# A change to a kernel

A Trainium2 kernel in raw Bass. Each change is traced through the code before it is run; then its result is given, and at the end why.

## The inputs

From the reference program:

~~~python
kernel_name = 'mk_cond_seq_d4_seqx_r4_9f18e1'
~~~

The reference program's inputs, by name, type and shape:

~~~text
x: float32 [4, 512, 512]
itok_B_17_1546: int32 [4]
itok_B_1_2: int32 [4]
_lenS: int32 [4]
L0_cond_Wq: float32 [512, 512]
L0_cond_Wk: float32 [512, 512]
L0_cond_Wv: float32 [512, 512]
L0_cond_Wp: float32 [512, 512]
L0_cond_bp: float32 [512]
L0_cond_cW1: float32 [512, 2048]
L0_cond_cb1: float32 [2048]
L0_cond_cW2: float32 [2048, 512]
L0_cond_cb2: float32 [512]
L0_cond_mW1: float32 [1024, 2048]
L0_cond_mb1: float32 [2048]
L0_cond_mW2: float32 [2048, 512]
L0_cond_mb2: float32 [512]
L1_cond_W_down: float32 [3, 512, 256]
L1_cond_b_down: float32 [3, 256]
L1_cond_W_up: float32 [3, 256, 512]
L1_cond_b_up: float32 [3, 512]
L1_cond_ln_w: float32 [3, 512]
L1_cond_ln_b: float32 [3, 512]
L2_cond_W_down: float32 [3, 512, 256]
L2_cond_b_down: float32 [3, 256]
L2_cond_W_up: float32 [3, 256, 512]
L2_cond_b_up: float32 [3, 512]
L2_cond_gamma: float32 [3, 512]
L2_cond_beta: float32 [3, 512]
L3_cond_W_down: float32 [3, 512, 256]
L3_cond_b_down: float32 [3, 256]
L3_cond_W_up: float32 [3, 256, 512]
L3_cond_b_up: float32 [3, 512]
L3_cond_gamma: float32 [3, 512]
L3_cond_beta: float32 [3, 512]
~~~

## The kernel

This version passes the check below. Parts that the changes do not touch are left out, as marked.

~~~python
from contextlib import ExitStack
import concourse.bass as bass
from concourse import mybir
F32 = mybir.dt.float32
F32R = mybir.dt.float32r
I32 = mybir.dt.int32
ALU = mybir.AluOpType
ACT = mybir.ActivationFunctionType
AX = mybir.AxisListType
P = 128
B = 4
S = 512
V = 512
# ... lines 14 to 17 left out
DT = V // P
MT = KB // P
HT = H // P
SCALE = V ** -0.5
# ... lines 22 to 26 left out
PSLOT = 3
# ... lines 28 to 30 left out
PAIRS = B // 2
QL = HT // 2
QC = 2
NCHUNK = 2 * QL // QC
NCH = PAIRS * NCHUNK
PROD = 7
# ... lines 37 to 43 stand in the diff
AHEAD = 5
RING = 6
NRAW = 3
# ... lines 47 to 54 left out
def aop_at(ci, q):
    p, l, c = chunk_of(ci)
    j = QC * c + q
    return p * AOP + (PROD * QL + 2 * PROD * j if l else PROD * j)
# ... lines 59 to 61 left out
    j, pos = divmod(r - l * PROD * QL, PROD * (l + 1))
    return (p * NCHUNK + l * (NCHUNK // 2) + j // QC, j % QC) + LAYER_STEPS[l][pos]
def used_after(ci, q, prod):
    return aop_at(ci, q) + LAST_OF[chunk_of(ci)[1]][prod] + 1
# ... lines 66 to 71 left out
def build(nc, wts, xin, bias_in, codes_in, experts_in, up_w, dn_w, wdu_all, pp_all, gb_all,
          bup_all, out):
    ctx = ExitStack()
    with ctx:
        base = -(-nc.sbuf_base // 64) * 64
        def at(name, kib, shape, dt=F32):
            return nc.alloc_sbuf_tensor_at(name, shape, dt, offset=base + int(kib * KiB))
        def sem(name):
            return ctx.enter_context(nc.semaphore(name))
# ... lines 81 to 86 left out
        uT = at("uT", 112, [P, 2, DT, S], F32R)
        v_n = at("v_n", 128, [P, 2, DT, V], F32R)
        pT = at("pT", 144, [P, 2, DT, S], F32R)
        wp_s = at("wp_s", 144, [P, 2, DT, V], F32R)
        wq_raw, wk_raw, wv_raw, wp_raw = (at(f"w{n}_raw", 112 + 8 * i, [P, DT, V]) for i, n in enumerate("qkvp"))
        res = at("res", 160, [P, B, DT, S])
# ... lines 93 to 102 stand in the diff
        g_hl = [at(f"g_hl{i}", 144 + 4 * i, [P, 2, S], F32R) for i in range(GHL)]
        u_t, v_t, w_t = (at(n, k, [P, S]) for n, k in (("u_t", 156), ("v_t", 158), ("w_t", 204)))
# ... lines 105 to 111 stand in the diff
        yf = [at(f"yf{i}", 192 + 2 * i, [P, S]) for i in range(DT)]
        wu = [at(f"wu{i}", 88 + 8 * i, [P, 2, MT, V], F32R) for i in range(2)]
        z = [at("z0", 104, [P, DT, V]), at("z1", 136, [P, DT, V])]
        h_hl = [at(f"h_hl{i}", 112 + 8 * i, [P, 2, MT, S], F32R) for i in range(2)]
# ... lines 116 to 141 left out
        feat_i = at("feat_i", 206.5 + 0.875 + 2 / 32, [P, DT], I32)
# ... lines 143 to 148 stand in the diff
        UP = bank[0:DT]
# ... lines 150 to 155 left out
        def f(ap):
            return ap.bitcast(F32)
# ... lines 158 to 174 left out
        dve_done = sem("dve_done")
# ... lines 176 to 185 left out
        t_sum = [sem(f"operand_sums_ready_{i}") for i in range(4)]
        op_hi = [sem(f"operand_hi_done_{i}") for i in range(4)]
        op_lo = [sem(f"operand_lo_done_{i}") for i in range(4)]
        s_astore = sem("second_pair_operands_stored")
        s_aload = [sem(f"second_pair_operand_landed_{i}") for i in range(PROD)]
# ... lines 191 to 193 left out
        aop_lo = sem("weight_operand_lo_done")
        aop_used = sem("weight_operand_used")
# ... lines 196 to 204 left out
        d_evac = sem("down_bank_added")
        s_xs = [sem(f"x_of_pair_landed_{i}") for i in range(PAIRS)]
        y0_sum = sem("y0_summed")
# ... lines 208 to 213 stand in the diff
        t_bc = [sem(f"unit_rows_landed_{i}") for i in range(2)]
# ... lines 215 to 217 left out
        t_y0hi = sem("y0_hi_done")
        t_y0lo = sem("y0_lo_done")
# ... lines 220 to 242 left out
        LOW, HIGH = 0, DT
        J_G, J_U0, J_VP, J_S0 = (DT * i for i in range(4))
        J_LOOP = 4 * DT
        JV, JPV, JU, JS = (J_LOOP + DT * i for i in (0, 2, 3, 4))
        JPT = JV + DT - 1
        PER = 5 * DT
        J_V3 = J_LOOP + (B - 1) * PER
        J_PT3 = J_V3 + DT - 1
        J_PV3 = J_V3 + 2 * DT
        def act_count(n):
            return n - DT * sum(b * PER + JPV + DT <= n for b in range(B))
        def src_pair(pair, y, n):
            return res[:, 2 * pair + n, 2 * y:2 * y + 2, :]
        def aop_src(n):
            ci, q, prod, part = aop_place(n)
            piece = piece_at(ci, q) + part
# ... lines 259 to 263 left out
        def y_ready(u, d):
            if u < 11:
                return t_yf, u * DT + d + 1
            by_act, by_dve = LAST_BY
# ... lines 268 to 277 stand in the diff
            for k in range(DT):
                for i, w in enumerate((wq_raw, wk_raw)):
                    sp.dma_start(w[:, k, :], wts[2 + i, :, k, :]).then_inc(s_wqk[i][k], 16)
            sp.dma_start(res[:, 0, :, :], xin[0]).then_inc(s_x, 16)
            for i, w in enumerate((wv_raw, wp_raw)):
# ... lines 283 to 314 left out
            def raw_piece(n):
                if n >= NRAW:
                    sp.wait_ge(sums_done, 4 * (n - NRAW) + 4)
                    sp.wait_ge(aop_lo, raw_done(n - NRAW)[0] + 1)
                sp.dma_start(rawp[n % NRAW][:, :, :].rearrange("p a n -> p (a n)"), up_w[n % PPIECE]).then_inc(s_raw[n % NRAW], 16)
            def down_weights(t):
# ... lines 321 to 326 stand in the diff
                p, l, c = chunk_of(ci)
# ... lines 328 to 333 left out
                while ci + 1 < NCH and issued < piece_at(ci + 1, 0) + NRAW and issued < PAIRS * PPIECE:
# ... lines 335 to 354 stand in the diff
                if u >= 2:
# ... lines 356 to 358 left out
            def unit_up(u):
                b = u % B
                if u >= 2:
                    sp.wait_ge(t_up, (u - 1) * DT)
                sp.dma_start(f(wu[u % 2][:, :, :, :]),
                             split_sets[bass.ds(u // B * EXPERTS + ex[b], 1), DT * KB // PC:NPC].rearrange("o c p e n -> p e (o c) n")).then_inc(t_wu[u % 2], 16)
# ... lines 365 to 374 left out
                sp.dma_start(bc[b % 2][:, 1, :], beta_bup[bass.ds(row, 1)].to_broadcast([P, V])).then_inc(t_bc[b % 2], 16)
# ... lines 376 to 393 stand in the diff
            unit_rows(1, 0, 1)
# ... lines 395 to 412 left out
        def _(pe):
# ... lines 414 to 482 left out
            def up_rows_ready(ci, q, prod, part):
                p, l, c = chunk_of(ci)
# ... lines 485 to 491 stand in the diff
                    pe.wait_ge(s_aload[prod], 16)
            def up_quad(ci, q):
                l = chunk_of(ci)[1]
                for pos, (prod, part) in enumerate(LAYER_STEPS[l]):
                    n = aop_at(ci, q) + pos
                    up_bank_free(ci, q, prod, part)
                    up_rows_ready(ci, q, prod, part)
                    pe.wait_ge(aop_lo, n + 1)
                    ops = c_ops if part else a_ops
# ... lines 501 to 507 stand in the diff
                Q = QC * ci + q
# ... lines 509 to 523 left out
            for ci in range(NCH):
# ... lines 525 to 527 left out
            def y0_to_rows(b):
# ... lines 529 to 535 stand in the diff
                    if b == 1:
# ... lines 537 to 543 left out
            def t_down_mm(u, b):
                pe.wait_ge(t_wd[u % 2], 16 * (u // 2 + 1))
                for m in range(MT):
                    if u < 2:
                        pe.wait_ge(d_evac, 8 * (NCH - 1) + DT + u * MT + m + 1)
                    elif u == 2:
                        pe.wait_ge(t_hf, (u - 2) * MT + m + 1)
# ... lines 551 to 558 stand in the diff
                                  lambda e: yT[b][:, e, k, :], k == 0, k == DT - 1)
# ... lines 560 to 609 left out
        def _(act):
            def hi_jobs(n, group, dst, scale=None, after=None, tiles=range(DT)):
                for m in tiles:
                    act.wait_ge(bank_full, n + (m + 1))
                    if scale is None:
                        nc.scalar.copy(dst(m), bank[group + m]).then_inc(act_done, 1)
                    else:
                        nc.scalar.activation(dst(m), bank[group + m], ACT.Identity, scale=scale).then_inc(act_done, 1)
                    if after is not None:
                        after(m)
# ... lines 620 to 632 left out
            def n_s(seq, m):
                return seq * DT + (m + 1)
            def attention_hi(s, i, after_sum=0, after_lo=0):
                if after_sum:
                    act.wait_ge(t_sum[s], after_sum)
                if after_lo:
# ... lines 639 to 645 stand in the diff
                    nc.scalar.copy(w[:, 0, k, :], raw_w[:, k, :]).then_inc(qk_hi, 1)
            x_hi_parts(0)
            hi_jobs(J_G, HIGH, lambda m: g_w[:, 0, m, :])
            for i, (w, raw_w) in enumerate(((wvT, wv_raw), (wp_s, wp_raw))):
                act.wait_ge(s_w[i], 16)
                nc.scalar.copy(w[:, 0, :, :], raw_w[:, :, :]).then_inc(s_whi[i], 1)
# ... lines 652 to 655 left out
            exp_jobs(0, LOW)
            for b in range(B - 1):
                n = b * PER
# ... lines 659 to 685 stand in the diff
                ci, q, prod, part = aop_place(n)
                piece = piece_at(ci, q) + part
                if prod in (P1, P2, P4):
                    act.wait_ge(s_raw[piece % NRAW], 16 * (piece // NRAW + 1))
                else:
                    act.wait_ge(sums_done, 4 * piece + {P5: 1, P6: 2, P7: 3, P3: 4}[prod])
# ... lines 692 to 694 left out
            def gelu(ci, q, what):
                p, l, c = chunk_of(ci)
                Q = QC * ci + q
                row, seq = {C11: (0, 0), C12: (0, 1), C21: (1, 0), C22: (1, 1)}[what]
# ... lines 699 to 722 left out
            def g_hi(ci, d):
                t = DSTEP * ci + d
                k, seq = divmod(d, 2)
                q, row = divmod(k, 2)
                act.wait_ge(gelu_done, 4 * (QC * ci + q) + {(0, 0): C11, (0, 1): C12, (1, 0): C21, (1, 1): C22}[row, seq] + 1)
                if t >= GHL:
# ... lines 729 to 747 stand in the diff
                weight_hi(n)
            for ci in range(NCH):
                p, l, c = chunk_of(ci)
                for q in range(QC):
                    for pos in range(len(LAYER_STEPS[l])):
# ... lines 753 to 755 left out
                        if pos == G12_AT[l] and q == 1:
                            gelu(ci, 0, C12)
                        if pos == G22_AT[l]:
                            gelu(ci, q, C22)
                        if pos == G11_AT[l]:
# ... lines 761 to 781 stand in the diff
                            at_ = PRE_AT[l].index(pos)
# ... lines 783 to 786 left out
                for d in range(DSTEP):
# ... lines 788 to 790 left out
                        g_hi(ci, d + 2)
# ... lines 792 to 808 stand in the diff
                    act.wait_ge(t_nmr, nmr_count(u, i))
                    nc.scalar.activation(z[u % 2][:, i, :], z[u % 2][:, i, :], ACT.Identity,
                                         scale=rstd[:, u % 2, i:i + 1], bias=nmr[:, u % 2, i:i + 1]).then_inc(t_zn, 1)
# ... lines 812 to 824 left out
            def y_scale(u, tiles=range(DT)):
                for d in tiles:
# ... lines 827 to 829 left out
                    dst = yf[d][:, :] if u < 8 else res[:, u % B, d, :]
                    nc.scalar.activation(dst, tr_bank(u, d), ACT.Identity,
                                         scale=pp[:, u % B, d:d + 1], bias=pp[:, u % B, 4 + d:5 + d]).then_inc(t_yf, 1)
                if u < 8:
# ... lines 834 to 849 stand in the diff
            y_scale(10)
# ... lines 851 to 853 left out
        def _(dve):
            def lo_jobs(n, group, tile, scale=None, tiles=range(DT), after=None):
                for m in tiles:
                    dve.wait_ge(act_done, act_count(n + (m + 1)))
                    if scale is None:
                        nc.vector.tensor_tensor(tile[:, 1, m, :], bank[group + m], f(tile[:, 0, m, :]), ALU.subtract).then_inc(dve_done, 1)
                    else:
                        nc.vector.scalar_tensor_tensor(out=tile[:, 1, m, :], in0=bank[group + m], scalar=scale, in1=f(tile[:, 0, m, :]),
                                                       op0=ALU.mult, op1=ALU.subtract).then_inc(dve_done, 1)
                    if after is not None:
                        after(m)
# ... lines 865 to 868 left out
            def softmax_jobs(n, seq):
                for m in range(DT):
                    dve.wait_ge(bank_full, n + (m + 1))
                    nc.vector.reduce_max(rowmax[:, m:m + 1], bank[LOW + m], AX.X).then_inc(s_rmax, 1)
                    dve.wait_ge(s_rmax, seq * DT + (m + 1))
                    nc.vector.tensor_scalar(negmax[:, m:m + 1], rowmax[:, m:m + 1], -1.0, None, ALU.mult).then_inc(s_nmax, 1)
                for m in range(DT):
                    dve.wait_ge(act_done, act_count(n + (m + 1)))
# ... lines 877 to 898 stand in the diff
                    dve.wait_ge(t_sum[s], 2)
# ... lines 900 to 906 stand in the diff
                nc.vector.tensor_tensor(w[:, 1, n // 2, :], raw_w[:, n // 2, :], f(w[:, 0, n // 2, :]), ALU.subtract).then_inc(qk_split, 1)
            x_lo_parts(0)
            lo_jobs(J_G, HIGH, g_w)
            for i, (w, raw_w) in enumerate(((wvT, wv_raw), (wp_s, wp_raw))):
                dve.wait_ge(s_whi[i], 1)
                nc.vector.tensor_tensor(w[:, 1, :, :], raw_w[:, :, :], f(w[:, 0, :, :]), ALU.subtract).then_inc(s_wsplit[i], 1)
# ... lines 913 to 921 left out
            for b in range(B):
                nc.vector.scalar_tensor_tensor(out=cbias[:, b, :], in0=feat_f, scalar=codes_f[:, b:b + 1], in1=cb2,
                                               op0=ALU.is_equal, op1=ALU.add).then_inc(s_cbias, 1)
            lo_jobs(J_VP, HIGH, vp_w)
# ... lines 926 to 953 stand in the diff
                dve.wait_ge(aop_hi, n + 1)
                nc.vector.tensor_tensor(ring[n % RING][:, 1, :], aop_src(n), f(ring[n % RING][:, 0, :]), ALU.subtract).then_inc(aop_lo, 1)
# ... lines 956 to 980 left out
            def g_lo(ci, d):
                t = DSTEP * ci + d
                k, seq = divmod(d, 2)
                q, row = divmod(k, 2)
                dve.wait_ge(g_hi_done, t + 1)
                nc.vector.tensor_tensor(g_hl[t % GHL][:, 1, :], g[:, q, 2 * row + seq, :], f(g_hl[t % GHL][:, 0, :]), ALU.subtract).then_inc(g_lo_done, 1)
            def down_add(ci, seq):
                p, l, c = chunk_of(ci)
# ... lines 989 to 997 stand in the diff
                    if l == 1 and c == 0:
                        nc.vector.scalar_tensor_tensor(out=dst, in0=bank[4 * seq + m], scalar=mb2[:, m:m + 1], in1=dst,
                                                       op0=ALU.add, op1=ALU.add).then_inc(d_evac, 1)
                    else:
                        nc.vector.tensor_tensor(dst, bank[4 * seq + m], dst, ALU.add).then_inc(d_evac, 1)
# ... lines 1003 to 1033 stand in the diff
            for ci in range(NCH):
                p, l, c = chunk_of(ci)
                for q in range(QC):
                    for pos in range(len(LAYER_STEPS[l])):
# ... lines 1038 to 1042 left out
                        if pos == W_AT[l]:
                            combine_w(ci, q)
                        if pos == C22_AT[l]:
# ... lines 1046 to 1068 stand in the diff
                            weight_lo(n + AHEAD)
                        if q == 1 and pos in PRE_AT[l]:
                            at_ = PRE_AT[l].index(pos)
# ... lines 1072 to 1075 left out
                for d in range(DSTEP):
                    if d == 0:
                        combine_12(ci, 1)
                    if 1 <= d and d + 2 < DSTEP:
# ... lines 1080 to 1098 stand in the diff
            def factors(u, k, n):
# ... lines 1100 to 1141 left out
            def y_lo(u):
                for d in range(DT):
                    dve.wait_ge(t_yhi, u * DT + d + 1)
                    nc.vector.tensor_tensor(yT[u % B][:, 1, d, :], yf[d][:, :], f(yT[u % B][:, 0, d, :]), ALU.subtract).then_inc(t_ylo, 1)
            def out_scale(u):
                for d in LAST_BY[1]:
# ... lines 1148 to 1163 stand in the diff
                    y0_rows(s + 1)
# ... lines 1165 to 1169 left out
        def _(pool):
# ... lines 1171 to 1185 left out
            def weight_sums(n):
                src, dst = rawp[n % NRAW], asum[n % 2]
                pool.wait_ge(s_raw[n % NRAW], 16 * (n // NRAW + 1))
                if n >= 2:
                    pool.wait_ge(aop_lo, raw_done(n - 2)[1] + 1)
                nc.gpsimd.tensor_tensor(dst[:, 0, :], src[:, 2, :], src[:, 3, :], ALU.add).then_inc(sums_done, 1)
                pool.wait_ge(sums_done, 4 * n + 1)
                nc.gpsimd.tensor_tensor(dst[:, 1, :], dst[:, 0, :], src[:, 0, :], ALU.subtract).then_inc(sums_done, 1)
# ... lines 1194 to 1205 stand in the diff
                i2 = u % 2
# ... lines 1207 to 1260 left out
    args.append(nc.dram_tensor(_OUT, (B, P, DT, S), F32, kind="ExternalOutput").ap())
# ... lines 1262 to 1265 left out
~~~

## The check

Each version is built for the chip and then run in the instruction-level simulator with its race detector on. The run must end, and the outputs must be finite and agree with the reference within bounds. A version can fail by a data race, a semaphore race, a deadlock, NaN or inf, wrong values, a read of memory that it has not written, or a refusal by the build. The simulator fills memory that was never written with NaN and refuses most reads of bytes that still belong to an earlier tile.

## Change 1, to the kernel above

~~~diff
--- before.py
+++ after.py
@@ -37,7 +37,8 @@
 P1, P6, P7, P5, P2, P4, P3 = range(PROD)
 BANK_OF = (0, 1, 2, 3, 0, 2, 3)
 LAYER_STEPS = (tuple((i, 0) for i in range(PROD)),
-               tuple((i, e) for e in range(2) for i in range(4)) + tuple((i, e) for i in range(4, PROD) for e in range(2)))
+               tuple((i, 0) for i in (P1, P6, P7, P5)) + tuple((i, 1) for i in (P1, P7, P5, P6))
+               + tuple((i, e) for i in (P2, P4, P3) for e in range(2)))
 LAST_OF = tuple(tuple(max(n for n, (j, _) in enumerate(steps) if j == i) for i in range(PROD)) for steps in LAYER_STEPS)
 AOP = QL * PROD * 3
 PPIECE = 3 * QL
@@ -93,10 +94,10 @@
         probs = at("probs", 192, [P, DT, S])
         prep = [at(f"prep{i}", k, [P, 2, PC]) for i, k in enumerate((56, 60, 200))]
         bsum = [at(f"bsum{i}", 192 + 2 * i, [P, V]) for i in range(2)]
-        a_ops = at("a_ops", 0, [P, PROD, 2, 2, S], F32R)
+        a_ops = [at(f"a_op{i}", 8 * i, [P, 2, 2, S], F32R) for i in range(PROD)]
         a_t3, a_t4 = (at(f"a_t{3 + i}", 8 * P4 + 4 * i, [P, 2, S]) for i in range(2))
-        c_ops = at("c_ops", 56, [P, PROD, 2, 2, S], F32R)
-        c_t3, c_t4 = (at(f"c_t{3 + i}", 56 + 8 * P4 + 4 * i, [P, 2, S]) for i in range(2))
+        c_ops = [at(f"c_op{i}", 56 + 8 * k, [P, 2, 2, S], F32R) for i, k in enumerate((1, 0, 3, 4, 2, 5, 6))]
+        c_t3, c_t4 = (at(f"c_t{3 + i}", 96 + 4 * i, [P, 2, S]) for i in range(2))
         asum = [at(f"asum{i}", 112 + 4 * i, [P, 4, 2 * P]) for i in range(2)]
         w_hl = [at(f"w_hl{i}", 120 + 4 * i, [P, 2, V], F32R) for i in range(2)]
         g = at("g", 128, [P, QC, 4, S])
@@ -105,7 +106,8 @@
         rawp = [at(f"rawp{i}", 160 + 4 * i, [P, 4, 2 * P]) for i in range(NRAW)]
         wraw = [at(f"wraw{i}", 172 + 2 * i, [P, V]) for i in range(2)]
         ring = [at(f"ring{i}", 192 + 2 * i, [P, 2, 2 * P], F32R) for i in range(RING)]
-        xs = [at(f"xs{i}", k, [P, 2, DT, S]) for i, k in enumerate((56, 48))]
+        xs = [at(f"xs{i}", k, [P, 2, DT, S]) for i, k in enumerate((56, 32))]
+        y0_hl = at("y0_hl", 72, [P, 2, 2, DT, S], F32R)
         yT = [at(f"yT{b}", 16 * b, [P, 2, DT, S], F32R) for b in range(B)]
         wd = [at(f"wd{i}", 64 + 8 * i, [P, 2, DT, KB], F32R) for i in range(2)]
         bup0 = at("bup0", 80, [P, B, V])
@@ -143,6 +145,7 @@
         wdu_split = nc.dram_tensor("wdu_split", (NPIECE, P, 2, PC), F32).ap()
         beta_bup = nc.dram_tensor("beta_bup", ((LAYERS - 1) * EXPERTS, V), F32).ap()
         y0_dram = nc.dram_tensor("y0_spill", (P, 2, DT, S), F32).ap()
+        y0_split = nc.dram_tensor("y0_split", (2, P, 2, DT, S), F32).ap()
         aop_dram = nc.dram_tensor("second_pair_operands", (PROD, P, 2, 2, S), F32).ap()
         psum = ctx.enter_context(nc.psum_tensor("psum", [P, BANKS, 512], F32))
         bank = [psum[:, i, :] for i in range(BANKS)]
@@ -208,6 +211,11 @@
         y0_done = sem("y0_done")
         s_spill = sem("y0_stored")
         s_y0in = [sem(f"y0_landed_{i}") for i in range(2)]
+        y0_hi_done = sem("first_pair_y0_hi_done")
+        y0_lo_done = sem("first_pair_y0_lo_done")
+        s_y0split = sem("first_pair_y0_split_stored")
+        s_yTin = [sem(f"y0_split_landed_{i}") for i in range(2)]
+        x_added = sem("x_of_second_pair_added")
         t_wd = [sem(f"down_weights_landed_{i}") for i in range(2)]
         t_wu = [sem(f"up_weights_landed_{i}") for i in range(2)]
         t_pp = [sem(f"unit_columns_landed_{i}") for i in range(B)]
@@ -268,10 +276,12 @@
             return (t_yf, u * DT + by_act.index(d) + 1) if d in by_act else (t_yv, by_dve.index(d) + 1)
         FINE = 10
         LAST_BY = (0, 2), (1, 3)
-        U_AT, V_AT, W_AT, C22_AT, C21_AT = (1, 5), (2, 6), (3, 7), (4, 8), (6, 12)
-        G12_AT, G22_AT, G11_AT, G21_AT = (1, 1), (5, 9), (5, 10), (6, 13)
+        U_AT, V_AT, W_AT, C22_AT, C21_AT = (1, 5), (2, 8), (3, 8), (4, 9), (6, 12)
+        G12_AT, G22_AT, G11_AT, G21_AT = (1, 1), (5, 10), (5, 11), (6, 13)
         PRE_AT = ((2, 3, 4, 5, 6), (4, 6, 8, 10, 12))
         C22, C11, C21, C12 = range(4)
+        A_ORDER = (P1, P3, P2, P7, P5, P6, P4), (P1, P2, P3, P7, P5, P6, P4)
+        C_ORDER = (P1, P7, P5, P6, P2, P4, P3)
         block = ctx.enter_context(nc.Block())
         @block.sync
         def _(sp):
@@ -321,6 +331,10 @@
                 if t >= 2:
                     sp.wait_ge(w_lo_done, t - 1)
                 sp.dma_start(wraw[t % 2][:, :], dn_w[t % (2 * HT)]).then_inc(s_wraw[t % 2], 16)
+            def next_a_operand(ci, i):
+                sp.wait_ge(s_astore, 16 * PROD)
+                sp.wait_ge(aop_used, aop_at(ci, 1) + LAYER_STEPS[1].index((i, 0)) + 1)
+                sp.dma_start(f(a_ops[i][:, :, :, :]), aop_dram[i]).then_inc(s_aload[i], 16)
             sp.wait_ge(op_lo[0], PROD)
             issued = 0
             for ci in range(NCH):
@@ -335,20 +349,30 @@
                     raw_piece(issued)
                     issued += 1
                 down_weights(4 * ci + 2)
+                if ci == NCHUNK - 1:
+                    for i in (P1, P6, P7, P5):
+                        next_a_operand(ci, i)
+                if ci == NCH - 1:
+                    for b in range(2):
+                        sp.wait_ge(aop_used, aop_at(ci, 1) + 2 + 2 * b)
+                        sp.dma_start(f(yT[b][:, :, :, :]), y0_split[b]).then_inc(s_yTin[b], 16)
                 down_weights(4 * ci + 3)
-                if ci == 0:
+                if 1 <= ci < 4:
                     sp.wait_ge(op_lo[1], PROD)
-                    for i in range(PROD):
-                        sp.dma_start(aop_dram[i], f(c_ops[:, i, :, :, :])).then_inc(s_astore, 16)
+                    for i in ((0, 1, 2), (3, 4), (5, 6))[ci - 1]:
+                        sp.dma_start(aop_dram[i], f(c_ops[i][:, :, :, :])).then_inc(s_astore, 16)
                 if ci == NCHUNK - 1:
-                    sp.wait_ge(s_astore, 16 * PROD)
-                    sp.wait_ge(aop_used, AOP)
-                    for i in range(PROD):
-                        sp.dma_start(f(a_ops[:, i, :, :, :]), aop_dram[i]).then_inc(s_aload[i], 16)
+                    for i in (P2, P4, P3):
+                        next_a_operand(ci, i)
+                    sp.wait_ge(aop_used, used_after(ci, 1, P6))
                     sp.dma_start(xs[0][:, :, :, :], xin[0:2].rearrange("b p k n -> p b k n")).then_inc(s_xs[0], 16)
-                if ci == NCHUNK:
+                if ci == NCHUNK + 1:
                     sp.wait_ge(y0_done, 2)
-                    sp.dma_start(y0_dram, res[:, 2:4, :, :]).then_inc(s_spill, 16)
+                    sp.dma_start(y0_dram, xs[0][:, :, :, :]).then_inc(s_spill, 16)
+                if ci == NCHUNK + 3:
+                    sp.wait_ge(y0_lo_done, DT)
+                    sp.dma_start(y0_split.rearrange("b p e k n -> p b e (k n)"),
+                                 f(y0_hl[:, :, :, :, :].rearrange("p b e k n -> p b e (k n)"))).then_inc(s_y0split, 16)
             split_sets = wdu_split.rearrange("(s c) p e n -> s c p e n", c=NPC)
             def unit_down(u):
                 b = u % B
@@ -376,18 +400,19 @@
             for i in range(PSLOT):
                 sp.wait_ge(p_free[i], 16 * (NPIECE // PSLOT + 1))
             sp.wait_ge(s_bsum_out, 16)
-            sp.wait_ge(s_spill, 16)
-            sp.wait_ge(aop_used, PAIRS * AOP)
+            sp.wait_ge(aop_lo, PAIRS * AOP)
+            sp.wait_ge(aop_used, aop_at(NCH - 1, 1) + LAYER_STEPS[1].index((P4, 0)) + 1)
+            sp.dma_start(xs[1][:, :, :, :], xin[2:4].rearrange("b p k n -> p b k n")).then_inc(s_xs[1], 16)
             sp.dma_start(res[:, 0, :, :], y0_dram[:, 0]).then_inc(s_y0in[0], 16)
             unit_down(0)
             for b in range(B):
                 sp.dma_start(bup0[:, b, :], bup_all[bass.ds(ex[b], 1)].to_broadcast([P, V])).then_inc(t_bup0, 16)
                 unit_columns(b, 0, b)
+            sp.wait_ge(aop_used, PAIRS * AOP)
+            unit_up(0)
             sp.wait_ge(w_lo_done, 4 * NCH)
             sp.dma_start(res[:, 1, :, :], y0_dram[:, 1]).then_inc(s_y0in[1], 16)
             unit_down(1)
-            unit_up(0)
-            sp.dma_start(xs[1][:, :, :, :], xin[2:4].rearrange("b p k n -> p b k n")).then_inc(s_xs[1], 16)
             unit_up(1)
             sp.wait_ge(d_used, 4 * DSTEP * NCH)
             unit_rows(0, 0, 0)
@@ -485,7 +510,7 @@
                 if c or q:
                     return
                 if part:
-                    pe.wait_ge(op_lo[2 + p], prod + 1)
+                    pe.wait_ge(op_lo[2 + p], C_ORDER.index(prod) + 1)
                 elif l == 0 and p == 0:
                     pe.wait_ge(op_lo[0], PROD)
                 elif l == 0:
@@ -501,7 +526,7 @@
                     for kk in range(2):
                         ins = mm3(bank[4 * q + BANK_OF[prod]],
                                   lambda e: ring[n % RING][:, e, kk * P:(kk + 1) * P],
-                                  lambda e: ops[:, prod, e, kk, :],
+                                  lambda e: ops[prod][:, e, kk, :],
                                   prod <= P5 and part == 0 and kk == 0, part == l and kk == 1, skip=prod > P5)
                     ins.then_inc(aop_used, 1)
             def down_bank_free(ci, q, m):
@@ -529,7 +554,7 @@
                 if b < 2:
                     pe.wait_ge(s_y0in[b], 16)
                 else:
-                    pe.wait_ge(y0_done, b + 1)
+                    pe.wait_ge(y0_done, 2 + DT * (b - 1))
                 for i in range(DT):
                     if b == 0:
                         pe.wait_ge(d_evac, 8 * (NCH - 1) + i + 1)
@@ -551,8 +576,10 @@
                     else:
                         pe.wait_ge(t_yf, (u - 3) * DT + m + 1)
                     for k in range(DT):
-                        if m == 0 and u < B:
-                            pe.wait_ge(t_y0lo, u * DT + (k + 1))
+                        if m == 0 and u < 2:
+                            pe.wait_ge(s_yTin[u], 16)
+                        elif m == 0 and u < B:
+                            pe.wait_ge(t_y0lo, (u - 2) * DT + (k + 1))
                         elif m == 0:
                             pe.wait_ge(t_ylo, (u - B) * DT + (k + 1))
                         ins = mm3(down_bank(u, m), lambda e: wd[b % 2][:, e, k, m * P:(m + 1) * P],
@@ -639,7 +666,7 @@
                     act.wait_ge(op_lo[s], after_lo)
                 src = (src_pair(s, 0, 0), src_pair(s, 0, 0), (a_t3, c_t3)[s][:, :, :], src_pair(s, 0, 1),
                        src_pair(s, 1, 0), (a_t4, c_t4)[s][:, :, :], src_pair(s, 1, 1))[i]
-                nc.scalar.copy((a_ops, c_ops)[s][:, i, 0, :, :], src).then_inc(op_hi[s], 1)
+                nc.scalar.copy((a_ops, c_ops)[s][i][:, 0, :, :], src).then_inc(op_hi[s], 1)
             for k in range(DT):
                 for i, (w, raw_w) in enumerate(((wqT, wq_raw), (wkT, wk_raw))):
                     act.wait_ge(s_wqk[i][k], 16)
@@ -659,27 +686,34 @@
                 def piece(c, m):
                     if m < PSLOT:
                         piece_hi(b + 1, c + m)
-                def first_pair_rows(m):
-                    if b == 2 and m < 3:
+                def after_v(m):
+                    piece(0, m)
+                    if b == 2:
                         if m == 0:
                             act.wait_ge(dve_done, PER + JPV + DT)
                         attention_hi(0, (P1, P3, P2)[m])
-                    elif b == 2:
-                        attention_hi(0, P7, after_sum=1)
-                hi_jobs(n + JV, LOW, lambda m: v_n[:, 0, m, :], after=lambda m: piece(0, m), tiles=(0, 1, 2))
-                hi_jobs(n + JPT, HIGH, lambda m: pT[:, 0, m, :], after=first_pair_rows)
+                def after_u(m):
+                    piece(2 * PSLOT, m)
+                    if b == 2 and m == 0:
+                        attention_hi(0, P4, after_sum=4, after_lo=PROD - 1)
+                hi_jobs(n + JV, LOW, lambda m: v_n[:, 0, m, :], after=after_v, tiles=(0, 1, 2))
+                hi_jobs(n + JPT, HIGH, lambda m: pT[:, 0, m, :])
                 hi_jobs(n + JV + DT, LOW, lambda m: v_n[:, 0, m, :], tiles=(3,))
-                if b == 2:
-                    attention_hi(0, P5, after_sum=2)
                 x_hi_parts(b + 1)
                 for m in range(PSLOT):
                     piece(PSLOT, m)
                 if b == 2:
+                    attention_hi(0, P7, after_sum=1)
+                    attention_hi(0, P5, after_sum=2)
                     attention_hi(0, P6, after_sum=3)
-                    attention_hi(0, P4, after_sum=4, after_lo=PROD - 1)
-                hi_jobs(n + JU, HIGH, lambda m: uT[:, 0, m, :], scale=SCALE, after=lambda m: piece(2 * PSLOT, m))
+                hi_jobs(n + JU, HIGH, lambda m: uT[:, 0, m, :], scale=SCALE, after=after_u)
                 exp_jobs(b + 1, LOW)
-            hi_jobs(J_V3, LOW, lambda m: v_n[:, 0, m, :], tiles=(0, 1, 2))
+            def second_pair_direct(m):
+                if m == 0:
+                    act.wait_ge(dve_done, 2 * PER + JPV + DT)
+                if m < 2:
+                    attention_hi(1, (P1, P2)[m])
+            hi_jobs(J_V3, LOW, lambda m: v_n[:, 0, m, :], tiles=(0, 1, 2), after=second_pair_direct)
             hi_jobs(J_PT3, HIGH, lambda m: pT[:, 0, m, :])
             hi_jobs(J_V3 + DT, LOW, lambda m: v_n[:, 0, m, :], tiles=(3,))
             def weight_hi(n):
@@ -729,19 +763,23 @@
                     act.wait_ge(d_used, 4 * (t - GHL + 1))
                 nc.scalar.copy(g_hl[t % GHL][:, 0, :], g[:, q, 2 * row + seq, :]).then_inc(g_hi_done, 1)
             def layer_hi(p, i):
-                if i == 0:
+                if i == P1:
                     act.wait_ge(d_evac, 8 * (p * NCHUNK + 3) + 2)
                     if p == 0:
                         act.wait_ge(s_astore, 16 * PROD)
                     else:
-                        act.wait_ge(y0_done, 2)
+                        act.wait_ge(s_spill, 16)
+                        act.wait_ge(s_y0split, 16)
                 if i in (P6, P7, P5, P4):
-                    act.wait_ge(t_sum[2 + p], {P5: 1, P6: 2, P7: 3, P4: 4}[i])
+                    act.wait_ge(t_sum[2 + p], {P7: 1, P5: 2, P6: 3, P4: 4}[i])
                 if i == P4:
-                    act.wait_ge(op_lo[2 + p], P7 + 1)
+                    act.wait_ge(op_lo[2 + p], C_ORDER.index(P7) + 1)
                 src = (src_pair(1, 0, 0), g[:, 1, 2:4, :], c_t3[:, :, :], g[:, 1, 0:2, :],
                        src_pair(1, 1, 0), c_t4[:, :, :], src_pair(1, 1, 1))[i]
-                nc.scalar.copy(c_ops[:, i, 0, :, :], src).then_inc(op_hi[2 + p], 1)
+                nc.scalar.copy(c_ops[i][:, 0, :, :], src).then_inc(op_hi[2 + p], 1)
+            def first_pair_y0_hi(seq, h):
+                act.wait_ge(y0_done, seq + 1)
+                nc.scalar.copy(y0_hl[:, seq, 0, 2 * h:2 * h + 2, :], xs[0][:, seq, 2 * h:2 * h + 2, :]).then_inc(y0_hi_done, 1)
             act.wait_ge(bank_full, J_PT3 + DT)
             act.wait_ge(p_free[2], 16 * (NPIECE // PSLOT + 1))
             for n in range(AHEAD):
@@ -761,21 +799,21 @@
                             gelu(ci, q, C11)
                         if pos == G21_AT[l]:
                             gelu(ci, q, C21)
-                        if ci == 0 and q == 0 and pos == 1:
+                        if ci == 0 and q == 0 and pos == 3:
                             act.wait_ge(dve_done, J_PV3 + DT)
+                            attention_hi(1, P3)
+                        if ci == 0 and q == 1 and pos == 0:
                             for i in range(2):
                                 act.wait_ge(p_free[i], 16 * (NPIECE // PSLOT + 1))
-                            attention_hi(1, P1)
-                        if ci == 0 and q == 0 and pos == 4:
-                            attention_hi(1, P3)
-                        if ci == 0 and q == 1 and pos == 0:
-                            attention_hi(1, P2)
-                        if ci == 0 and q == 1 and pos == 5:
                             attention_hi(1, P7, after_sum=1)
+                        if ci == 0 and q == 1 and pos == 3:
+                            attention_hi(1, P5, after_sum=2)
+                        if ci == NCHUNK + 1 and pos in (2, 4):
+                            first_pair_y0_hi(q, (2, 4).index(pos))
                         if ci % NCHUNK == 4 and q == 0 and pos == 0:
                             layer_hi(p, P1)
                         if ci % NCHUNK == 4 and q == 0 and pos < PROD - 1:
-                            layer_hi(p, pos + 1)
+                            layer_hi(p, C_ORDER[pos + 1])
                         if n + AHEAD < PAIRS * AOP:
                             weight_hi(n + AHEAD)
                         if q == 1 and pos in PRE_AT[l]:
@@ -792,17 +830,12 @@
                     if d in (2, 4):
                         down_weight_hi(ci, d // 2 + 1)
                     if ci == 0 and d == 1:
-                        attention_hi(1, P5, after_sum=2)
+                        attention_hi(1, P6, after_sum=3)
                     if ci == 0 and d == 4:
-                        attention_hi(1, P6, after_sum=3)
-                    if ci == 0 and d == 6:
                         attention_hi(1, P4, after_sum=4, after_lo=PROD - 1)
             def y0_hi(b):
-                if b < 2:
-                    act.wait_ge(s_y0in[b], 16)
-                else:
-                    act.wait_ge(y0_done, b + 1)
                 for d in range(DT):
+                    act.wait_ge(y0_done, 2 + DT * (b - 2) + d + 1)
                     nc.scalar.copy(yT[b][:, 0, d, :], res[:, b, d, :]).then_inc(t_y0hi, 1)
             def z_norm(u, tiles=range(DT)):
                 for i in tiles:
@@ -834,16 +867,15 @@
                     for d in range(DT):
                         act.wait_ge(t_yf, u * DT + d + 1)
                         nc.scalar.copy(yT[u % B][:, 0, d, :], yf[d][:, :]).then_inc(t_yhi, 1)
-            y0_hi(0)
-            y0_hi(1)
+            y0_hi(2)
             for s in range(12):
                 if 2 <= s < 11:
                     z_norm(s - 2)
                 h_gelu(s)
                 if s == 11:
                     z_norm(9)
-                if s < 2:
-                    y0_hi(2 + s)
+                if s == 0:
+                    y0_hi(3)
                 if 2 <= s:
                     y_scale(s - 2)
             z_norm(10)
@@ -877,22 +909,23 @@
                     nc.vector.reciprocal(rowinv[:, m:m + 1], rowsum[:, m:m + 1]).then_inc(s_rinv, 1)
                     dve.wait_ge(s_rinv, seq * DT + (m + 1))
                     nc.vector.tensor_scalar(probs[:, m, :], probs[:, m, :], rowinv[:, m:m + 1], None, ALU.mult).then_inc(dve_done, 1)
-            def attention_rows(n, group, b):
+            def attention_rows(n, group, b, after=None):
                 for m in range(DT):
                     dve.wait_ge(bank_full, n + (m + 1))
                     nc.vector.tensor_scalar(res[:, b, m, :], bank[group + m], bp[:, m:m + 1], None, ALU.add).then_inc(dve_done, 1)
-            A_ORDER = (P1, P3, P2, P7, P5, P6, P4)
+                    if after is not None:
+                        after(m)
             def attention_lo(s, i):
-                dve.wait_ge(op_hi[s], A_ORDER.index(i) + 1)
+                dve.wait_ge(op_hi[s], A_ORDER[s].index(i) + 1)
                 ops = (a_ops, c_ops)[s]
                 src = (src_pair(s, 0, 0), src_pair(s, 0, 0), (a_t3, c_t3)[s][:, :, :], src_pair(s, 0, 1),
                        src_pair(s, 1, 0), (a_t4, c_t4)[s][:, :, :], src_pair(s, 1, 1))[i]
-                nc.vector.tensor_tensor(ops[:, i, 1, :, :], src, f(ops[:, i, 0, :, :]), ALU.subtract).then_inc(op_lo[s], 1)
+                nc.vector.tensor_tensor(ops[i][:, 1, :, :], src, f(ops[i][:, 0, :, :]), ALU.subtract).then_inc(op_lo[s], 1)
             def attention_sum(s, i):
                 b11, b12, b21, b22 = (src_pair(s, y, n) for y in range(2) for n in range(2))
                 if i == P7:
-                    dve.wait_ge(dve_done, (PER + JPV + DT, J_PV3 + DT)[s])
-                    nc.vector.tensor_tensor((a_t3, c_t3)[s][:, :, :], b22, b12, ALU.subtract).then_inc(t_sum[s], 1)
+                    dve.wait_ge(dve_done, PER + JPV + DT)
+                    nc.vector.tensor_tensor(a_t3[:, :, :], b22, b12, ALU.subtract).then_inc(t_sum[s], 1)
                 if i == P5:
                     nc.vector.tensor_tensor(b12, b12, b11, ALU.subtract).then_inc(t_sum[s], 1)
                 if i == P6:
@@ -900,7 +933,7 @@
                     nc.vector.tensor_tensor(b11, b22, b12, ALU.subtract).then_inc(t_sum[s], 1)
                 if i == P4:
                     dve.wait_ge(t_sum[s], 3)
-                    nc.vector.tensor_tensor((a_t4, c_t4)[s][:, :, :], b21, b11, ALU.subtract).then_inc(t_sum[s], 1)
+                    nc.vector.tensor_tensor(a_t4[:, :, :], b21, b11, ALU.subtract).then_inc(t_sum[s], 1)
             for n in range(2 * DT):
                 w, raw_w = ((wqT, wq_raw), (wkT, wk_raw))[n % 2]
                 dve.wait_ge(qk_hi, n + 1)
@@ -926,28 +959,28 @@
             softmax_jobs(J_S0, 0)
             for b in range(B - 1):
                 n = b * PER
-                def first_pair_rows(m):
-                    if b == 2 and m < 3:
+                def after_v(m):
+                    if b == 2:
                         attention_lo(0, (P1, P3, P2)[m])
-                    elif b == 2:
-                        attention_sum(0, P7)
-                        attention_sum(0, P5)
-                lo_jobs(n + JV, LOW, v_n, tiles=(0, 1, 2))
-                lo_jobs(n + JPT, HIGH, pT, after=first_pair_rows)
+                def after_rows(m):
+                    if b == 2:
+                        attention_sum(0, (P7, P5, P6, P4)[m])
+                        if m > 0:
+                            attention_lo(0, (P7, P5, P6)[m - 1])
+                def after_u(m):
+                    if b == 2 and m == 0:
+                        attention_lo(0, P4)
+                lo_jobs(n + JV, LOW, v_n, tiles=(0, 1, 2), after=after_v)
+                lo_jobs(n + JPT, HIGH, pT)
                 lo_jobs(n + JV + DT, LOW, v_n, tiles=(3,))
-                if b == 2:
-                    attention_lo(0, P7)
-                    attention_lo(0, P5)
                 x_lo_parts(b + 1)
-                if b == 2:
-                    attention_sum(0, P6)
-                    attention_lo(0, P6)
-                    attention_sum(0, P4)
-                    attention_lo(0, P4)
-                attention_rows(n + JPV, LOW, b)
-                lo_jobs(n + JU, HIGH, uT, scale=SCALE)
+                attention_rows(n + JPV, LOW, b, after=after_rows)
+                lo_jobs(n + JU, HIGH, uT, scale=SCALE, after=after_u)
                 softmax_jobs(n + JS, b + 1)
-            lo_jobs(J_V3, LOW, v_n, tiles=(0, 1, 2))
+            def second_pair_direct(m):
+                if m < 2:
+                    attention_lo(1, (P1, P2)[m])
+            lo_jobs(J_V3, LOW, v_n, tiles=(0, 1, 2), after=second_pair_direct)
             lo_jobs(J_PT3, HIGH, pT)
             lo_jobs(J_V3 + DT, LOW, v_n, tiles=(3,))
             def weight_lo(n):
@@ -989,9 +1022,9 @@
                 for m in range(DT):
                     dst = res[:, 2 + seq, m, :]
                     dve.wait_ge(d_used, 4 * DSTEP * ci + 24 + 4 * seq + m + 1)
+                    if ci == NCH - 1:
+                        dve.wait_ge(x_added, seq + 1)
                     if l == 0 and c == 0:
-                        if p == 1:
-                            dve.wait_ge(s_spill, 16)
                         nc.vector.tensor_scalar(dst, bank[4 * seq + m], cbias[:, 2 * p + seq, m:m + 1], None, ALU.add).then_inc(d_evac, 1)
                         continue
                     dve.wait_ge(d_evac, 8 * (ci - 1) + 4 * seq + m + 1)
@@ -1003,31 +1036,39 @@
             def layer_sum(p, i):
                 b11, b12, b21, b22 = (src_pair(1, y, n) for y in range(2) for n in range(2))
                 t1, t2 = g[:, 1, 0:2, :], g[:, 1, 2:4, :]
-                if i == P5:
+                if i == P7:
                     dve.wait_ge(d_evac, 8 * (p * NCHUNK + 4))
-                    nc.vector.tensor_tensor(t1, b12, b11, ALU.subtract).then_inc(t_sum[2 + p], 1)
-                if i == P6:
-                    dve.wait_ge(t_sum[2 + p], 1)
-                    nc.vector.tensor_tensor(t2, b22, t1, ALU.subtract).then_inc(t_sum[2 + p], 1)
-                if i == P7:
                     if p == 0:
                         dve.wait_ge(s_astore, 16 * PROD)
                     nc.vector.tensor_tensor(c_t3[:, :, :], b22, b12, ALU.subtract).then_inc(t_sum[2 + p], 1)
+                if i == P5:
+                    nc.vector.tensor_tensor(t1, b12, b11, ALU.subtract).then_inc(t_sum[2 + p], 1)
+                if i == P6:
+                    dve.wait_ge(t_sum[2 + p], 2)
+                    nc.vector.tensor_tensor(t2, b22, t1, ALU.subtract).then_inc(t_sum[2 + p], 1)
                 if i == P4:
-                    dve.wait_ge(t_sum[2 + p], 2)
+                    dve.wait_ge(t_sum[2 + p], 3)
                     nc.vector.tensor_tensor(c_t4[:, :, :], b21, t2, ALU.subtract).then_inc(t_sum[2 + p], 1)
             def layer_lo(p, i):
-                dve.wait_ge(op_hi[2 + p], i + 1)
+                dve.wait_ge(op_hi[2 + p], C_ORDER.index(i) + 1)
                 src = (src_pair(1, 0, 0), g[:, 1, 2:4, :], c_t3[:, :, :], g[:, 1, 0:2, :],
                        src_pair(1, 1, 0), c_t4[:, :, :], src_pair(1, 1, 1))[i]
-                nc.vector.tensor_tensor(c_ops[:, i, 1, :, :], src, f(c_ops[:, i, 0, :, :]), ALU.subtract).then_inc(op_lo[2 + p], 1)
-            def y0_add(p, seq):
-                dve.wait_ge(s_xs[p], 16)
-                dve.wait_ge(d_evac, 8 * NCHUNK * (p + 1))
-                nc.vector.tensor_tensor(res[:, 2 + seq, :, :], res[:, 2 + seq, :, :], xs[p][:, seq, :, :], ALU.add).then_inc(y0_sum, 1)
-            def y0_clip(p, seq):
-                dve.wait_ge(y0_sum, 2 * p + seq + 1)
-                nc.vector.tensor_scalar(res[:, 2 + seq, :, :], res[:, 2 + seq, :, :], 0.0, 1.0, ALU.max, ALU.min).then_inc(y0_done, 1)
+                nc.vector.tensor_tensor(c_ops[i][:, 1, :, :], src, f(c_ops[i][:, 0, :, :]), ALU.subtract).then_inc(op_lo[2 + p], 1)
+            def y0_add(seq):
+                dve.wait_ge(s_xs[0], 16)
+                dve.wait_ge(d_evac, 8 * NCHUNK)
+                nc.vector.tensor_tensor(xs[0][:, seq, :, :], res[:, 2 + seq, :, :], xs[0][:, seq, :, :], ALU.add).then_inc(y0_sum, 1)
+            def y0_clip(seq):
+                dve.wait_ge(y0_sum, seq + 1)
+                nc.vector.tensor_scalar(xs[0][:, seq, :, :], xs[0][:, seq, :, :], 0.0, 1.0, ALU.max, ALU.min).then_inc(y0_done, 1)
+            def x_add(seq):
+                dve.wait_ge(s_xs[1], 16)
+                dve.wait_ge(d_evac, 8 * (NCH - 1))
+                nc.vector.tensor_tensor(res[:, 2 + seq, :, :], res[:, 2 + seq, :, :], xs[1][:, seq, :, :], ALU.add).then_inc(x_added, 1)
+            def second_pair_y0(seq):
+                for m in range(DT):
+                    dve.wait_ge(d_evac, 8 * (NCH - 1) + 4 * seq + m + 1)
+                    nc.vector.tensor_scalar(res[:, 2 + seq, m, :], res[:, 2 + seq, m, :], 0.0, 1.0, ALU.max, ALU.min).then_inc(y0_done, 1)
             for n in range(AHEAD):
                 weight_lo(n)
             attention_rows(J_PV3, HIGH, B - 1)
@@ -1046,23 +1087,24 @@
                             combine_22(ci, q)
                         if pos == C21_AT[l]:
                             combine_21(ci, q)
-                        if ci == 0 and q == 0 and pos == 2:
-                            attention_lo(1, P1)
-                        if ci == 0 and q == 0 and pos == 5:
+                        if ci == 0 and q == 0 and pos == 4:
                             attention_lo(1, P3)
                         if ci == 0 and q == 1 and pos == 1:
-                            attention_lo(1, P2)
-                        if ci == 0 and q == 1 and pos == 4:
-                            attention_sum(1, P7)
+                            attention_lo(1, P7)
+                        if ci == 0 and q == 1 and pos == 5:
+                            attention_lo(1, P5)
                         if ci == NCHUNK and pos == 3:
-                            (y0_add, y0_clip)[q](0, 0)
+                            y0_add(q)
+                        if ci == NCHUNK and pos == 5:
+                            y0_clip(q)
                         if ci % NCHUNK == 4 and q == 0 and pos == 0:
+                            layer_sum(p, P7)
                             layer_sum(p, P5)
+                            layer_lo(p, P1)
+                        if ci % NCHUNK == 4 and q == 0 and 1 <= pos < PROD:
+                            layer_lo(p, C_ORDER[pos])
+                        if ci % NCHUNK == 4 and q == 0 and pos == 1:
                             layer_sum(p, P6)
-                            layer_lo(p, P1)
-                            layer_sum(p, P7)
-                        if ci % NCHUNK == 4 and q == 0 and 1 <= pos < PROD:
-                            layer_lo(p, pos)
                         if ci % NCHUNK == 4 and q == 0 and pos == 3:
                             layer_sum(p, P4)
                         if n + AHEAD < PAIRS * AOP:
@@ -1080,19 +1122,16 @@
                         g_lo(ci, d + 2)
                     if d in (2, 4):
                         down_weight_lo(ci, d // 2 + 1)
-                    if ci == 0 and d in (0, 3, 5):
-                        attention_sum(1, {0: P5, 3: P6, 5: P4}[d])
-                    if ci == 0 and d in (1, 2, 4, 6):
-                        attention_lo(1, {1: P7, 2: P5, 4: P6, 6: P4}[d])
-                    if ci == NCHUNK and d == 0:
-                        y0_add(0, 1)
-                    if ci == NCHUNK and d == 1:
-                        y0_clip(0, 1)
+                    if ci == 0 and d in (2, 5):
+                        attention_lo(1, {2: P6, 5: P4}[d])
+                    if ci == NCH - 1 and d in (2, 3):
+                        x_add(d - 2)
                 down_add(ci, 0)
                 down_add(ci, 1)
             def y0_rows(b):
                 dve.wait_ge(t_bup0, 16 * B)
-                dve.wait_ge(t_y0lo, (b + 1) * DT)
+                if b >= 2:
+                    dve.wait_ge(t_y0lo, (b - 1) * DT)
                 dve.wait_ge(t_rows_full, (b + 1) * DT)
                 for i in range(DT):
                     nc.vector.tensor_tensor(res[:, b, i, :], UP[i], bup0[:, b, :], ALU.add).then_inc(t_res_done, 1)
@@ -1148,16 +1187,14 @@
                     dve.wait_ge(t_tr, u * DT + d + 1)
                     nc.vector.tensor_scalar(res[:, u % B, d, :], tr_bank(u, d), pp[:, u % B, d:d + 1], pp[:, u % B, 4 + d:5 + d],
                                             ALU.mult, ALU.add).then_inc(t_yv, 1)
+            second_pair_y0(0)
+            second_pair_y0(1)
             y0_rows(0)
             for s in range(13):
                 if s < 12:
                     h_lo(s)
                 if s == 0:
                     y0_rows(1)
-                    y0_add(1, 0)
-                    y0_clip(1, 0)
-                    y0_add(1, 1)
-                    y0_clip(1, 1)
                 if 1 <= s < 13:
                     z_stats(s - 1)
                 if 1 <= s < 3:
@@ -1194,12 +1231,32 @@
                 nc.gpsimd.tensor_tensor(dst[:, 2, :], src[:, 0, :], src[:, 2, :], ALU.subtract).then_inc(sums_done, 1)
                 pool.wait_ge(sums_done, 4 * n + 3)
                 nc.gpsimd.tensor_tensor(dst[:, 3, :], src[:, 1, :], dst[:, 1, :], ALU.subtract).then_inc(sums_done, 1)
+            def second_pair_sums(h):
+                b11, b12, b21, b22 = (src_pair(1, y, n) for y in range(2) for n in range(2))
+                if h == 0:
+                    pool.wait_ge(dve_done, J_PV3 + DT)
+                    nc.gpsimd.tensor_tensor(c_t3[:, :, :], b22, b12, ALU.subtract).then_inc(t_sum[1], 1)
+                    nc.gpsimd.tensor_tensor(b12, b12, b11, ALU.subtract).then_inc(t_sum[1], 1)
+                else:
+                    pool.wait_ge(t_sum[1], 2)
+                    nc.gpsimd.tensor_tensor(b11, b22, b12, ALU.subtract).then_inc(t_sum[1], 1)
+                    pool.wait_ge(t_sum[1], 3)
+                    nc.gpsimd.tensor_tensor(c_t4[:, :, :], b21, b11, ALU.subtract).then_inc(t_sum[1], 1)
+            def first_pair_y0_lo(seq):
+                for h in range(2):
+                    pool.wait_ge(y0_hi_done, 2 * seq + h + 1)
+                    hl = y0_hl[:, seq, :, 2 * h:2 * h + 2, :]
+                    nc.gpsimd.tensor_tensor(hl[:, 1, :, :], xs[0][:, seq, 2 * h:2 * h + 2, :], f(hl[:, 0, :, :]), ALU.subtract).then_inc(y0_lo_done, 1)
             pool.wait_ge(bank_full, J_V3)
             for n in range(PAIRS * PPIECE):
                 weight_sums(n)
-            for b in range(B):
+                if n in (1, 2):
+                    second_pair_sums(n - 1)
+                if n in (PPIECE + 4, PPIECE + 5):
+                    first_pair_y0_lo(n - PPIECE - 4)
+            for b in range(2, B):
                 for d in range(DT):
-                    pool.wait_ge(t_y0hi, b * DT + d + 1)
+                    pool.wait_ge(t_y0hi, (b - 2) * DT + d + 1)
                     nc.gpsimd.tensor_tensor(yT[b][:, 1, d, :], res[:, b, d, :], f(yT[b][:, 0, d, :]), ALU.subtract).then_inc(t_y0lo, 1)
             pool.wait_ge(s_half, 1)
             for u in range(12):
~~~

### Trace

Step 1. The hunks in order.
- `LAYER_STEPS[1]` becomes P1a, P6a, P7a, P5a, P1c, P7c, P5c, P6c, P2a, P2c, P4a, P4c, P3a, P3c.
- `a_ops` and `c_ops` become lists. The `c_ops` offsets are P1 64, P6 56, P7 80, P5 88, P2 72, P4 96, P3 104. `c_t3` and `c_t4` are at 96 and 100.
- `xs[1]` moves to 32, `y0_hl` is new at 72, and `y0_split` is a new DRAM tensor.
- There are new semaphores for y0 hi/lo, the split store and load, and the x add.
- The `*_AT` tables change, and `A_ORDER` and `C_ORDER` are defined.
- SP: operand stores spread over ci 1 to 3, per-operand reloads, y0 spill from `xs[0]`, split store at ci 11, `yT` loads at ci 15, tail reordered.
- PE: the `op_lo` index, `ops[prod]`, and waits for `y0_done` and `s_yTin`.
- ACT: attention copies moved, `layer_hi` reordered with two new waits, `first_pair_y0_hi`, and `y0_hi` limited to b 2 and 3.
- DVE: attention halves moved, `layer_sum` and `layer_lo` reordered, y0 done in `xs[0]`, plus `x_add` and `second_pair_y0`.
- Pool: `second_pair_sums` and `first_pair_y0_lo`.

Step 2. Does the step table match the combines? Old layer 1 had P1c at 4, P6c at 5, P7c at 6 and P5c at 7, with U, V, W, C22 at 5, 6, 7, 8, so each sits one step after its product. New P1c at 4 gives U at 5. P6c at 7 gives V at 8, W follows at 8, and C22 is at 9. P4c stays at 11 with C21 at 12. DVE has issued `weight_lo` five steps ahead, so a combine at 8 never waits for a weight that DVE itself still owes. The table holds. The combine bodies are left out.

Step 3. First-pair attention order. ACT does P1, P3, P2, then P7, P5, P6, P4, and `A_ORDER[0]` says the same. DVE sums P7 after row tile 0, P5 after 1, P6 after 2, P4 after 3. The lo of P7, P5, P6 follows at tiles 1, 2, 3. ACT's P4 needs `t_sum[0]` 4 and `op_lo[0]` 6, both reached after tile 3. P6 overwrites b11 after the lo of P1: its wait for `t_sum[0]` 2 shows the P5 sum complete, and the lo of P1 is earlier on DVE than that sum. There is no cycle.

Step 4. Second pair. ACT and DVE both follow P1, P2, P3, P7, P5, P6, P4. Pool overwrites b12 after `pool.wait_ge(dve_done, J_PV3 + DT)`. The lo of P1 precedes those rows on DVE, so the later b11 overwrite is safe as well. Pool's b11 write waits for `t_sum[1]` 2, a completion count. The b12 read by c_t3 and the following b12 write cover the same partitions per Q7 core, and by the Trainium skill's GPSIMD Engine Reference each core takes its share in order; no wait stands between the two, so whether the race detector accepts that order is left open here. All Pool operands are SBUF. P1 and P2 land at 64 to 80 during J_V3. The owner of those bytes in that phase is in left-out lines, so nothing is concluded there.

Step 5. `layer_hi` and `layer_lo`. The loop tests `ci % NCHUNK == 4` as the start of layer 1, so NCHUNK is 8 and NCH is 16. At pos 0 ACT issues P1 and P7, then P5 at 1, P6 at 2, P2 at 3, P4 at 4, P3 at 5. DVE sums P7 and P5 at pos 0, P6 at 1, P4 at 3, so ACT's counts 1, 2, 3, 4 are met. P4's hi at 96 to 100 replaces `c_t3` only after `op_lo` 2, which is the lo of P7. Within the set of operands the order is sound.

Step 6. The new tensor `y0_hl` against the same bytes. Its size is 2*2*4*512*4 = 32 KiB, so it spans 72 to 104. Sequence 1 starts at 88, with its hi at 88 to 96 and its lo at 96 to 104. `c_t3` is 4 KiB at 96 to 100, so it overlaps sequence 1's lo part.

Step 7. Who reads `y0_hl`? At ci 11 SP waits `y0_lo_done` 4 (two sequences times two halves, which matches) and starts the DMA into `y0_split`, incrementing `s_y0split` on completion. That DMA reads all 32 KiB.

Step 8. Who next writes 96 to 100? At ci 12, q 0, pos 0, p 1, DVE runs `layer_sum(p, P7)` first. Its waits are `dve.wait_ge(d_evac, 8 * (p * NCHUNK + 4))`, which is 96, and `if p == 0: dve.wait_ge(s_astore, 16 * PROD)`. For p 1 only `d_evac` 96 remains, and DVE's own down adds of ci 11 produce that. Then it writes `c_t3[:, :, :]`.

Step 9. Does another path carry the store's completion to DVE? The semaphore is new, so every wait on it is in the diff. The only one is `act.wait_ge(s_y0split, 16)` in `layer_hi` for P1. DVE first consumes that at `dve.wait_ge(op_hi[2 + p], C_ORDER.index(i) + 1)` in `layer_lo(p, P1)`, issued after the P7 and P5 sums. ACT's `weight_hi(n + AHEAD)` of that pos follows its `layer_hi`, but DVE's matching `weight_lo` also comes after the sum. Down adds of ci 11 depend on PE, g halves and down weights of ci 11, all ahead of ACT's wait. SP's later loads do not help: the Trainium skill's "DMA: Bandwidth & Descriptors" says only the full completion semaphore shows a DMA finished, and later DMAs on one queue prove nothing about earlier ones. The read by the store and the DVE write are unordered.

Step 10. Neighbours of that place. The c_t4 sum at pos 3 follows the lo of P1, so it is ordered through ACT's wait. ACT's P1 copy to 64 is covered by `s_spill` for `xs[0]` at 56 to 72. The t1 write goes to `g`, outside `y0_hl`. Only the P7 sum escapes.

Step 11. Remaining places. `y0_add` writes `xs[0]` after the load, and the clip follows `y0_sum`. `down_add` at ci 8 could overwrite `res` only after `y0_add`, whose completion (`y0_sum`) the clips wait for earlier on DVE. For b 2 and 3, `y0_done` counts 2+4 and 2+8 match four clips each. `s_yTin[b]` waits 16 and each load issues once. Reloads at ci 7 wait on PE steps whose raw pieces were issued earlier in the SP loop. No deadlock shows.

Step 12. Weighing. The unordered pair of Steps 6 to 9 exists on every schedule as a missing ordering, even if the store usually ends in time. A race detector should report the DVE write of `c_t3` at ci 12 against the DMA read of `y0_hl`. Nothing earlier in the printed lines fails. The forecast is a data race.

Verdict before the run: it fails with a data race (chance of passing: 8 in 100).

### Result

The version failed with a data race.

~~~text
RaceCondition: Single-core race (core 0)
WRITE(c_t3_86) without proper synchronization with prior op READ(y0_hl_112) that updates first_pair_y0_split_stored to 16, but this WRITE only waited on first_pair_y0_split_stored >= 0. The prior op is SDMA packets on HWDGE queue of SP (qSPDynamicHW) engines 0,1,2,3,4,5,6,7,8,9,10,11,12,13,14,15 (#191 on engine 0).
Prior Instruction I-577 :  SP DMACopy wait:S[first_pair_y0_lo_done]>=4 out=[dt.float32@y0_split_set:[[4096, 128], [524288, 2], [1, 4096]]] in=[dt.float32@y0_hl_112_set:[[8192, 128], [4096, 2], [1, 4096]]] queue=qSPDynamicHW mode=Copy oob_is_err=True cce_op=AluOpType.bypass single_packet=False ant_dge_precooked=True  update:S[first_pair_y0_split_stored]+=16
Current Instruction I-12090 : DVE TensorTensor wait:S[down_bank_added]>=96 out=[dt.float32@c_t3_86_set:[[1024, 128], [1, 1024]]] in=[dt.float32@res_63_set+7168:[[8192, 128], [1, 1024]], dt.float32@res_63_set+6144:[[8192, 128], [1, 1024]]] op=AluOpType.subtract  update:S[operand_sums_ready_3]++1
~~~

## Trying a fix

Steps 6 to 9 found it. I-12090 is `layer_sum(1, P7)` writing `c_t3_86` after only `down_bank_added` 96. I-577 is the store reading `y0_hl_112`. DVE needs `s_y0split` 16 itself, since ACT's wait reaches it only after that write.

~~~diff
--- before.py
+++ after.py
@@ -1041,4 +1041,6 @@
                     if p == 0:
                         dve.wait_ge(s_astore, 16 * PROD)
+                    else:
+                        dve.wait_ge(s_y0split, 16)
                     nc.vector.tensor_tensor(c_t3[:, :, :], b22, b12, ALU.subtract).then_inc(t_sum[2 + p], 1)
                 if i == P5:
~~~

The store adds 16 once, so the new wait holds the `c_t3` write until its whole read has ended. SP issues the store at ci 11 behind Pool's lo parts, which need nothing DVE does at ci 12, and ACT already takes the same wait, so no cycle appears. The two layouts keep their space. The remaining risk is a later race in the reordered tail around `xs[1]`, `yT` or the unit weights, partly in left-out lines. Chance of passing: 80 in 100.

The patched version passed the check.

The pass confirms that the one added wait closes the race and leaves no deadlock in the simulator; the patched version was not run on a chip. It cures the fault and keeps the new layout. What it gives up is this: the P7 sum, and the P5 sum queued behind it, can no longer overlap the store, although the P5 sum writes `g` and has no need to wait. The printed lines show no second place to mend.

## Why change 1 failed

The deciding rule comes from the Trainium skill's DMA page: only the full 16 shows that a DMA has finished, so the writing engine has to be ordered after it. In the passing kernel `layer_sum(p, P7)` stood after `layer_lo(p, P1)`, and no `y0_hl` lay on those bytes. A chip has the same hole: a late read would store part of `c_t3` as y0's lo part; whether timing exposes it was not run.

The trace in hindsight. The forecast was right, and Steps 6 to 9 decided it. Step 9 is too broad where it says that later DMAs on one queue prove nothing about earlier ones: within one ring a later packet's write does come after an earlier packet's read. Its conclusion holds all the same, since the message reports the store's read and the P7 sum's write as unordered. Step 2 leaves the combine bodies unseen, Step 4 leaves open who owned 64 to 80 during J_V3, and Step 11's claim that the raw pieces "were issued earlier" leans on partly omitted SP lines. The patched version differs only by the added wait, so for the simulator its pass settles these doubts.

To carry over. When a change lays a new DMA source over scratch bytes and also moves a write of that scratch forward, check that the write is ordered after the DMA's read, for example by a wait for its full count. Another engine's wait serves too, but only if the writing engine is ordered after it before that write.
